# A change to a kernel

A Trainium2 kernel in raw Bass. Each change is traced through the code before it is run; then its result is given, and at the end why.

## The inputs

From the reference program:

~~~python
kernel_name = 'mk_gnn_resnorm_d2_gnn_r8_f34a00'
~~~

The reference program's inputs, by name, type and shape:

~~~text
x: float32 [3125, 1024]
src: int32 [50000]
dst: int32 [50000]
L0_gnn_W: float32 [1024, 1024]
L0_gnn_att_src: float32 [4, 256]
L0_gnn_att_dst: float32 [4, 256]
L0_gnn_bias: float32 [1024]
L1_gnn_rms_w: float32 [1024]
L1_gnn_W_down: float32 [1024, 256]
L1_gnn_Wl: float32 [256, 256]
L1_gnn_Wr: float32 [256, 256]
L1_gnn_att: float32 [4, 64]
L1_gnn_W_up: float32 [256, 1024]
~~~

## The kernel

This version passes the check below. Parts that the changes do not touch are left out, as marked.

~~~python
import concourse.bass as bass
from concourse import mybir
from contextlib import ExitStack
F32 = mybir.dt.float32
I32 = mybir.dt.int32
BF16 = mybir.dt.bfloat16
ALU = mybir.AluOpType
ACT = mybir.ActivationFunctionType
AX = mybir.AxisListType
P = 128
N, E, D, H, C = 3125, 50000, 1024, 4, 256
HID = 256
HD = HID // H
KD = D // P
KH = HID // P
NT = -(-N // P)
# ... lines 17 to 20 left out
NC = -(-E // P)
# ... lines 22 to 24 left out
U = 4
LOWT = BF16
WN = 64
NW = -(-N // WN)
NWP = 2 * NT
T = -(-(NC + NW - 1) // (2 * U)) * 2 * U
MISS = 4096.0
TB = T // NB
NG = T // U
NGC = -(-NC // U)
RINGC = 64
GU = 5
# ... lines 37 to 52 left out
XLW = HID + H
XRW = HID + 2 * H
HS = HD + 2
def wait(eng, sem, value):
    if not isinstance(value, int) or value > 0:
        eng.wait_ge(sem, value)
class Chain:
    def __init__(self, eng, sem, per=0, base=0):
        self.eng, self.sem, self.per, self.base, self.k = eng, sem, per, base, 0
# ... lines 62 to 68 left out
def pipelined(eng, n, stages, ahead=4, ring=2, unroll=1, stops=()):
    last = n + max(lag for lag, _ in stages)
    first = ahead + -ahead % ring
    body = ring * unroll
    count = max(0, (n - first) // body)
    def turns(v0, v1):
        for v in range(v0, min(v1, last)):
            for lag, f in stages:
                t = v - lag
                if 0 <= t < n:
                    f(t, t % ring, t // ring)
    turns(0, first)
    at, end = first, first + count * body
    for stop, act in [*stops, (end, None)]:
        assert at <= stop <= end and (stop - first) % body == 0
        if stop > at:
            with eng.Fori(0, (stop - at) // body) as i:
                for par in range(body):
                    for lag, f in stages:
                        c = at + par - lag
                        f(body * i + c, c % ring, unroll * i + c // ring)
        at = stop
        if act:
            act()
    turns(end, last)
def bc(ap, shape):
    return ap.to_broadcast(shape)
class StepTiles:
    def __init__(self, eng, dtab, name, steps=U, tiles=NT):
        self.eng, self.dtab, self.steps, self.tiles = eng, dtab, steps, tiles
        self.regs = [eng.alloc_register(f"{name}_d{j}") for j in range(steps)]
    def load(self, g):
        self.eng.reg_load(self.regs, self.dtab[0:1, bass.ds(g * self.steps, self.steps)])
        return [self.eng.snap(r, min_val=0, max_val=self.tiles - 1) for r in self.regs]
class PoolGather:
    def __init__(self, pool, rows, bound):
        self.pool, self.bound, self.rows = pool, bound, rows
        pool.reg_mov(bound, rows - 1)
    def wait(self, sem, value):
        if isinstance(value, int) and value <= 0:
            return
        self.pool.wait_ge(sem, value)
        self.pool.reg_alu(self.bound, self.bound, self.rows - 1, ALU.min)
    def rows_of(self, out, table, idx):
        return self.pool.indirect_dma_start(out, None, table, bass.IndirectOffsetOnAxis(ap=idx, axis=0),
                                            bounds_check=self.bound, oob_is_err=False)
ROW = E // 125
EC = -(-E // P)
# ... lines 117 to 119 left out
def order_edges(nc, sem, psum, dst, src, dst_t, src_t, bound, load_weights, arena,
                constants):
    assert KEY_BLOCKS * KEYS == E and ROW * 125 == E
    with ExitStack() as ph:
        def sb(name, shape, dt=F32):
            return ph.enter_context(nc.sbuf_tensor("order_" + name, shape, dt))
# ... lines 126 to 136 left out
        edge = sb("edge", [P, EC])
# ... lines 138 to 245 left out
def gnn_kernel(nc, x, src, dst, w0, att_s, att_d, bias, rms_w, w_down, wl, wr, att1, w_up, out):
    dst_t = nc.dram_tensor("dst_ordered", (E,), I32, kind="Internal").ap()
    src_t = nc.dram_tensor("src_ordered", (E,), I32, kind="Internal").ap()
    edge_t = nc.dram_tensor("edge_table", (T, 4 * P), F32, kind="Internal").ap()
    local_t = nc.dram_tensor("local_dst", (T, P), BF16, kind="Internal").ap()
    low_t = nc.dram_tensor("src_low", (T, P), BF16, kind="Internal").ap()
# ... lines 252 to 258 stand in the diff
        return top.enter_context(nc.semaphore(name))
    setup_sems = []
# ... lines 261 to 266 stand in the diff
        ident = keep("ident", [P, P])
        iotar = keep("iotar", [P, P])
        pidx = keep("pidx", [P, 1])
        ldst = keep("ldst", [P, T])
        wdst = keep("wdst", [P, T])
        isrc = keep("isrc", [P, T], I32)
        csrc = keep("csrc", [P, T], I32)
        isfirst = keep("isfirst", [P, T])
        tabs = keep("tabs", [P, T], I32)
        dtab, wtab, ctab, tick = tabs[0:1, :], tabs[32:33, :], tabs[64:65, :], tabs[96:97, :]
# ... lines 277 to 286 left out
        w_sb = front.enter_context(nc.sbuf_tensor("w0_sb", [P, KD, D], F32))
# ... lines 288 to 296 left out
        s_fetched = sem("p1_fetched")
# ... lines 298 to 311 left out
        with ExitStack() as ph:
            def sb(name, shape, dt=F32):
                return ph.enter_context(nc.sbuf_tensor(name, shape, dt))
# ... lines 315 to 320 left out
            QUADS = [range(q, min(q + GROUPS, NPAIR)) for q in range(0, NPAIR, GROUPS)]
# ... lines 322 to 382 left out
            s_lt = setup_sem("s_ltst")
# ... lines 384 to 391 left out
            s_at = setup_sem("s_at")
            s_all = setup_sem("s_all")
            s_as = setup_sem("s_as")
            s_low = setup_sem("s_low")
            s_lowst = setup_sem("s_lowst")
            def load_weights(sp):
                sp.dma_start(atts, att_s.rearrange("h c -> (h c)").partition_broadcast(P)).then_inc(s_att, 16)
                sp.dma_start(attd, att_d.rearrange("h c -> (h c)").partition_broadcast(P)).then_inc(s_att, 16)
                for k in range(KD):
                    sp.dma_start(w_sb[:, k, :], w0[k * P:(k + 1) * P, :]).then_inc(s_w[k >= W_FIRST], 16)
# ... lines 402 to 461 left out
            with nc.Block() as block:
# ... lines 463 to 543 left out
                def _(pe):
# ... lines 545 to 556 left out
                    def products_a(q):
                        if q == 0:
                            pe.wait_ge(s_wa, 1)
                        tiles = min(2 * QUADS[q][-1] + 2, NT)
# ... lines 561 to 723 left out
        rows = w_sb[:].rearrange("p (g j) n -> p g j n", g=2)
        with ExitStack() as ph:
            def sb(name, shape, dt=F32):
                return ph.enter_context(nc.sbuf_tensor(name, shape, dt))
            xp_st = sb("xp_st", [P, 2, D])
            bias_bc = sb("bias_bc", [P, D])
            lt = sb("lt_bc", [P, GU, U, P], BF16)
            onehot_t = sb("onehot_t", [P, 2, U, P], BF16)
# ... lines 732 to 739 left out
            KEPT = 12
# ... lines 741 to 765 stand in the diff
                with eng.Fori(1, PICK_UNITS // 2) as pair:
# ... lines 767 to 770 left out
            with nc.Block() as block:
# ... lines 772 to 775 left out
                def _(sp):
                    sp.dma_start(bias_bc[:], bias.partition_broadcast(P)).then_inc(s_bias, 16)
                    def store_xp(u, s, m):
                        sp.wait_ge(s_xe, u + 1)
                        sp.dma_start(xp_t[bass.ds(u * P, P), :], xp_st[:, s, :]).then_inc(s_xs[s], 16)
                    pipelined(sp, NT - 1, [(0, store_xp)], 2, 2)
                    sp.wait_ge(s_xe, NT)
# ... lines 783 to 786 left out
                def _(act):
                    def load_low(u, n):
                        wait(act, s_hl, 2 * u + n - 1)
# ... lines 790 to 832 left out
                def _(pe):
                    tiles = StepTiles(pe, dtab, "p1")
# ... lines 835 to 928 left out
                def _(dve):
                    nc.vector.tensor_copy(w9[:, :, 2 * H], isfirst[:])
                    chunks = StepTiles(dve, ctab, "p1_c", U, NGC * U)
                    last_group = dve.alloc_register("p1_last")
                    group_of = dve.alloc_register("p1_last_bounded")
                    def onehots(g, i, s, m):
                        dve.wait_ge(s_lt[i], 16 * m + 16)
                        wait(dve, s_pg, g - 1)
                        nc.vector.tensor_scalar(onehot_t[:, s].rearrange("p j e -> p (j e)"),
                                                lt[:, i].rearrange("p j e -> p (j e)"), pidx[:], None,
                                                ALU.is_equal).then_inc(s_ot, 1)
                    def reduce(g, i, s):
# ... lines 941 to 943 left out
                    def logits(g, i, s, picks):
                        cs = chunks.load(g)
# ... lines 946 to 1089 left out
                    last.then_inc(s_xe, 1)
                    scan.end(link.k)
        with ExitStack() as ph:
            def sb(name, shape, dt=F32):
# ... lines 1094 to 1099 stand in the diff
            s_o = sem("p2_o")
            s_pa = sem("p2_pa")
            s_mm = sem("p2_mm")
            s_acc = sem("p2_acc")
            with nc.Block() as block:
                @block.gpsimd
                def _(pool):
                    nc.gpsimd.memset(acc[:, NU:NT, :], 0.0).then_inc(s_zero, 1)
                    gather = PoolGather(pool, N, bound)
# ... lines 1109 to 1118 left out
                def _(act):
                    def weights(g, s, m):
                        s = s % 2
                        act.wait_ge(s_o, g + 1)
                        for j in range(U):
                            wait(act, s_mm, (g - 2) * U + j + 1)
                            for h in range(H):
                                last = nc.scalar.activation(wone[:, s, j, h, :], onehot[:, s, j, :], ACT.Copy,
                                                            scale=w9[:, bass.ds(g * U + j, 1), h:h + 1].rearrange("p a b -> p (a b)"))
# ... lines 1128 to 1149 left out
                def _(dve):
                    tiles = StepTiles(dve, wtab, "p2", U, NW)
# ... lines 1152 to 1184 left out
        with ExitStack() as ph:
            def sb(name, shape, dt=F32):
                return ph.enter_context(nc.sbuf_tensor(name, shape, dt))
            zn = sb("zn", [P, NT, W9])
            wd = sb("wd", [P, KD, HID])
            rmsw = sb("rmsw", [P, KD])
            wlr = sb("wlr", [P, KH, 2 * XLW])
            att_bc = sb("att_bc", [P, HID])
# ... lines 1193 to 1196 left out
            eps = sb("eps", [P, 2])
            xpt = sb("xpt", [P, 3, D])
            xin = sb("xin5", [P, 3, D])
            g0 = w9[:].rearrange("p t n -> p (t n)")[:, 0:3 * D].rearrange("p (s n) -> p s n", s=3)
            y = sb("y", [P, 3, D])
            xT = sb("xT5", [P, 2, KD, P])
            st = sb("st5", [P, 2, 12])
            mv = sb("mv", [P, 2, 2])
            mark = sb("mark5", [P, 1])
            sd = sb("sd", [P, 2])
            rs = sb("rs", [P, 2, 2])
            ss = sb("ss", [P, 2])
            sr = sb("sr", [P, 2])
            rr = sb("rr", [P, 2])
            hd = sb("hd", [P, 2, HID])
            hT = sb("hT", [P, 2, KH, P])
            xls = sb("xls", [P, 2, XLW])
            tmp2 = sb("tmp52", [P, HID])
            relu_part = sb("relu_part", [P, H])
# ... lines 1216 to 1235 stand in the diff
                    def store_x1(t, s, m):
                        s2, m2, s3, m3 = slots(s, m)
                        order.wait(S["x1"], t + 1)
                        pool.dma_start(x1_t[bass.ds(t * P, P), :], y[:, s3, :]).then_inc(s_x1s[s3], 16)
                    def store_xl(t, s, m):
                        s2, m2, s3, m3 = slots(s, m)
                        order.wait(S["sf"], t + 1)
                        pool.dma_start(xl_t[bass.ds(t * P, P), :], xls[:, s2, 0:XLW]).then_inc(s_xls[s2], 16)
                    pipelined(pool, NT, [(3, store_x1), (6, store_xl)], AHEAD, 6)
                @block.sync
                def _(sp):
                    def load_sums(t, s, m):
                        s2, m2, s3, m3 = slots(s, m)
                        wait(sp, S["mv"], t - 2)
# ... lines 1250 to 1252 left out
                                             accw[WN * a:WN * (a + 1), bass.ds(2 * t + b, 1), :]
                                             .rearrange("p a n -> p (a n)")).then_inc(s_g[s3], 16)
# ... lines 1255 to 1277 stand in the diff
                    for s in range(2):
# ... lines 1279 to 1287 stand in the diff
                            last = nc.scalar.activation(
                                g0[:, s3, h * C:(h + 1) * C], g0[:, s3, h * C:(h + 1) * C], ACT.Copy,
                                scale=rz[:, bass.ds(t, 1), h:h + 1].rearrange("p a n -> p (a n)"))
                        last.then_inc(S["y0"], 1)
                    def deviation(t, s, m):
                        s2, m2, s3, m3 = slots(s, m)
                        act.wait_ge(S["mv"], t + 1)
                        nc.scalar.activation(sd[:, s2:s2 + 1], mv[:, s2, 1:2], ACT.Sqrt, bias=eps[:, 0:1])                          .then_inc(S["sd"], 1)
                    def normalise(t, s, m):
                        s2, m2, s3, m3 = slots(s, m)
                        act.wait_ge(S["rs"], t + 1)
                        nc.scalar.activation(y[:, s3, :], y[:, s3, :], ACT.Identity, bias=rs[:, s2, 1:2],
                                             scale=rs[:, s2, 0:1]).then_inc(S["x1"], 1)
                        act.wait_ge(S["E"], t + 1)
# ... lines 1302 to 1307 stand in the diff
                                             psum[:, 2 * s2:2 * s2 + 2].rearrange("p a b -> p (a b)"),
                                             ACT.Copy).then_inc(S["xT"], 1)
                    def take_hT(t, s, m):
                        s2, m2, s3, m3 = slots(s, m)
                        act.wait_ge(S["ht"], t + 1)
                        wait(act, S["lr"], t - 1)
                        nc.scalar.activation(hT[:, s2].rearrange("p k n -> p (k n)"), psum[:, 5, 0:HID],
                                             ACT.Copy).then_inc(S["hT"], 1)
                    def take_xlr(t, s, m):
                        s2, m2, s3, m3 = slots(s, m)
                        act.wait_ge(S["lr"], t + 1)
                        wait(act, S["sf"], t - 1)
                        wait(act, s_xls[s2], 16 * m2)
                        nc.scalar.activation(xls[:, s2, :], psum[:, 6, 0:XLW], ACT.Copy).then_inc(S["xlr"], 1)
                        nc.scalar.activation(xr[:, bass.ds(t, 1), 0:XLW].rearrange("p a n -> p (a n)"),
                                             psum[:, 7, 0:XLW], ACT.Copy).then_inc(S["xlr"], 1)
                    pipelined(act, NT, [(5, take_hT), (6, take_xlr), (3, normalise), (3, take_xT), (2, deviation),
                                        (0, divide)], AHEAD, 6)
                @block.tensor
                def _(pe):
                    for b in range(2):
                        last = nc.tensor.matmul(psum[WN * b:WN * (b + 1), 0, 0:NT * W9], ident[:, 0:WN],
# ... lines 1330 to 1336 stand in the diff
                        wait(pe, S["xT"], t - 1)
                        for k in range(KD):
                            last = nc.tensor.transpose(psum[:, 2 * s2 + k // 4, (k % 4) * P:(k % 4 + 1) * P],
                                                       y[:, s3, k * P:(k + 1) * P], ident[:])
                        last.then_inc(S["tr"], 1)
# ... lines 1342 to 1347 stand in the diff
                                                    start=(k == 0), stop=(k == KD - 1))
                        last.then_inc(S["hp"], 1)
                    def transposes_h(t, s, m):
                        s2, m2, s3, m3 = slots(s, m)
                        pe.wait_ge(S["hd"], t + 1)
                        wait(pe, S["hT"], t)
                        for k in range(KH):
                            last = nc.tensor.transpose(psum[:, 5, k * P:(k + 1) * P], hd[:, s2, k * P:(k + 1) * P], ident[:])
                        last.then_inc(S["ht"], 1)
                    def left_right(t, s, m):
                        s2, m2, s3, m3 = slots(s, m)
                        pe.wait_ge(S["hT"], t + 1)
                        if isinstance(t, int) and t == 0:
                            pe.wait_ge(S["wd"], 2)
                        wait(pe, S["xlr"], 2 * t)
                        for k in range(KH):
                            nc.tensor.matmul(psum[:, 6, 0:XLW], hT[:, s2, k, :], wlr[:, k, 0:XLW],
                                             start=(k == 0), stop=(k == KH - 1))
                            last = nc.tensor.matmul(psum[:, 7, 0:XLW], hT[:, s2, k, :], wlr[:, k, XLW:2 * XLW],
                                                    start=(k == 0), stop=(k == KH - 1))
                        last.then_inc(S["lr"], 1)
                    pipelined(pe, NT, [(5, transposes_h), (4, down), (3, transposes), (5, left_right)], AHEAD, 6)
                @block.vector
                def _(dve):
                    sums = Chain(dve, sem("n_zc"))
                    dve.wait_ge(S["zt"], 1)
                    sums(nc.vector.tensor_copy(zn[:].rearrange("p t n -> p (t n)"), psum[:, 0, 0:NT * W9]))
# ... lines 1375 to 1387 stand in the diff
                        for k in range(KH):
                            for i in range(2):
                                for h in range(H):
                                    n = (k * 2 + i) * H + h
                                    w_cols = i * XLW + h * HD
                                    last = nc.vector.tensor_tensor_reduce(
                                        out=y[:, 2, n * HD:(n + 1) * HD], in0=wlr[:, k, w_cols:w_cols + HD],
                                        in1=att_lin[:, h * HD:(h + 1) * HD], scale=1.0, scalar=0.0, op0=ALU.mult,
                                        op1=ALU.add, accum_out=wlr[:, k, i * XLW + HID + h:i * XLW + HID + h + 1])
                        last.then_inc(S["wd"], 1)
                    def combine(t, s, m):
                        s2, m2, s3, m3 = slots(s, m)
                        linkB.tile(t)
                        wait(dve, S["tr"], t - 2)
                        wait(dve, s_x1s[s3], 16 * m3)
                        dve.wait_ge(S["y0"], t + 1)
                        dve.wait_ge(s_ld[s3], 32 * m3 + (48 if isinstance(t, int) and t == NT - 1 else 32))
# ... lines 1405 to 1418 left out
                    def factors(t, s, m):
# ... lines 1420 to 1423 left out
                        nc.vector.tensor_scalar(rs[:, s2, 1:2], mv[:, s2, 0:1], rs[:, s2, 0:1], -1.0, ALU.mult, ALU.mult)                            .then_inc(S["rs"], 1)
                        nc.vector.tensor_scalar(ss[:, s2:s2 + 1], mv[:, s2, 1:2], rs[:, s2, 0:1], rs[:, s2, 0:1],
                                                ALU.mult, ALU.mult).then_inc(S["E"], 1)
                    def rms(t, s, m):
                        s2, m2, s3, m3 = slots(s, m)
                        dve.wait_ge(S["sr"], t + 1)
                        nc.vector.reciprocal(rr[:, s2:s2 + 1], sr[:, s2:s2 + 1]).then_inc(S["rr"], 1)
                    def scale_h(t, s, m):
                        s2, m2, s3, m3 = slots(s, m)
                        dve.wait_ge(S["hp"], t + 1)
                        dve.wait_ge(S["rr"], t + 1)
                        wait(dve, S["ht"], t - 1)
                        nc.vector.tensor_scalar(hd[:, s2, :], psum[:, 4, 0:HID], rr[:, s2:s2 + 1], None, ALU.mult)                            .then_inc(S["hd"], 1)
                    linkS = Chain(dve, sem("n_sfc"), 3)
                    def self_logit(t, s, m):
# ... lines 1439 to 1441 left out
                        dve.wait_ge(S["xlr"], 2 * t + 2)
                        wait(dve, S["sf"], t)
                        linkS(nc.vector.tensor_tensor(tmp2[:], xls[:, s2, 0:HID], xrt[:, 0:HID], ALU.add))
                        nc.vector.tensor_tensor(both[:], xls[:, s2, HID:XLW], xrt[:, HID:XLW], ALU.add)
                        linkS(nc.vector.scalar_tensor_tensor(out=tmp2[:], in0=tmp2[:], scalar=0.0, in1=att_relu[:],
                                                             op0=ALU.max, op1=ALU.mult))
# ... lines 1448 to 1454 stand in the diff
        scan_buf = scan_rows.enter_context(nc.sbuf_tensor("scan_buf", [P, 4 * SCAN], F32))
        v, sv, fw, bw = (scan_buf[0:TB, i * SCAN:(i + 1) * SCAN].rearrange("p (b h e) -> p b h e", b=NB, h=H) for i in range(4))
# ... lines 1457 to 1459 left out
        with ExitStack() as ph:
            def sb(name, shape, dt=F32):
                return ph.enter_context(nc.sbuf_tensor(name, shape, dt))
# ... lines 1463 to 1475 stand in the diff
            s_fetched, s_ot, s_pg, s_pr, s_sc, s_pd, s_pt, s_lg = (
                sem("q_" + n) for n in "fetched ot pg pr sc pd pt lg".split())
            PE_STOPS = [n + 3 + -(n + 3) % 4 for n in block_end]
            OLDEST = (NW - 1) // U
            with nc.Block() as block:
                @block.gpsimd
                def _(pool):
                    gather = PoolGather(pool, N, bound)
                    for g in range(NGC + 2):
                        if g >= 2:
                            gather.wait(s_r[g % 2], 64 * (g // 2))
                            gather.wait(s_fetched, g - 2)
                            nc.gpsimd.memset(tick[:, g - 2:g - 1], 0).then_inc(s_fetched, 1)
                        if g < NGC:
                            old = g - RINGC // U
                            if old >= 0:
                                gather.wait(s_xe[(old + OLDEST) % 4], 64 * ((old + OLDEST) // 4 + 1))
                                gather.wait(s_pg, old + OLDEST + 1)
                            for c in range(g * U, (g + 1) * U):
# ... lines 1495 to 1557 stand in the diff
                        for j in range(U):
                            nc.tensor.matmul(psum[:, 4 * s2 + j, 0:XRW], onehot_t[:, s2, j, :],
                                             xr[:, bass.ds(ds[j], 1), :].rearrange("p a n -> p (a n)"),
                                             start=True, stop=False)
                        pe.wait_ge(s_fetched, done)
                        for j in range(U):
                            last = nc.tensor.matmul(psum[:, 4 * s2 + j, 0:XLW], ident[:],
                                                    rows[:, bass.ds(ss[j], 1), :].rearrange("p a n -> p (a n)"),
                                                    start=False, stop=True)
                        last.then_inc(s_pg, 1)
                    def transpose_logits(b):
                        pe.wait_ge(s_lg, block_end[b])
# ... lines 1570 to 1577 left out
                    pipelined(pe, NG, [(0, group)], 12, unroll=2,
# ... lines 1579 to 1593 stand in the diff
                        nc.vector.scalar_tensor_tensor(out=prod[:, s], in0=psum[:, 4 * s:4 * s + 4, 0:HID], scalar=0.0,
                                                       in1=bc(att_relu[:].unsqueeze(1), [P, U, HID]),
# ... lines 1596 to 1598 left out
                                                op=ALU.add, axis=AX.X).then_inc(s_pt, 1)
# ... lines 1600 to 1605 stand in the diff
                        nc.vector.tensor_tensor(v[:, b].rearrange("p (k h) e -> p k h e", k=2),
# ... lines 1607 to 1616 left out
                    def join(b):
# ... lines 1618 to 1629 stand in the diff
        wu = accf[:, SUMS0 + 2 * SUMS:][:, 0:KH * D].rearrange("p (k n) -> p k n", k=KH)
        xl_in = accf[:, 0:NWP * P].rearrange("p (w n) -> p w n", n=P)
        x1_in = accf[:, NT * D - 2 * D:].rearrange("p (s n) -> p s n", s=2)
        assert SUMS0 + 2 * SUMS + KH * D <= NT * D - 2 * D
        s_last = [sem("f_" + n) for n in ("wu", "xl")]
        s_x1 = [sem(f"f_x1{i}") for i in range(2)]
        with ExitStack() as ph:
            def sb(name, shape, dt=F32):
# ... lines 1638 to 1644 stand in the diff
                             xe_t.rearrange("(g a) p n -> g a p n", a=2)[bass.ds(g, 1)]
# ... lines 1646 to 1664 left out
            s_o, s_mp, s_ma, s_mm, s_acc = (sem("r_" + n) for n in "o mp ma mm acc".split())
# ... lines 1666 to 1669 left out
            with nc.Block() as block:
                @block.sync
                def _(sp):
                    def load(g, s, m):
                        if isinstance(g, int) and g < FIRST:
                            return
                        wait(sp, s_ma, (g - 2) * U2)
                        wait(sp, s_mp, g - 2)
                        load_rows(sp, g, s)
# ... lines 1679 to 1693 left out
                def _(act):
                    def weights(g, s, m):
# ... lines 1696 to 1701 left out
                        for j in range(U2):
                            for h in range(POOL_HEADS, H):
                                last = nc.scalar.activation(
                                    msg[:, s, j, h, 0:HD], rows[:, r, j, h * HD:(h + 1) * HD], ACT.Copy,
                                    scale=w9[:, bass.ds(g * U2 + j, 1), h:h + 1].rearrange("p a b -> p (a b)"))
# ... lines 1707 to 1730 left out
                def _(dve):
                    tiles = StepTiles(dve, wtab, "r1", U4, NW)
# ... lines 1733 to 1759 left out
        with ExitStack() as ph:
            def sb(name, shape, dt=F32):
                return ph.enter_context(nc.sbuf_tensor(name, shape, dt))
# ... lines 1763 to 1765 left out
            eps = sb("eps9", [P, 1])
# ... lines 1767 to 1771 left out
            mv = sb("mv9", [P, 2, 2])
            mark = sb("mark9", [P, 1])
            sd = sb("sd9", [P, 2])
            rs = sb("rs9", [P, 2, 2])
            F = {n: sem("f_" + n) for n in "z eps zc own_w own_e own g tr gT up s mv sd D rs o".split()}
            s_out = [sem(f"f_out{i}") for i in range(2)]
            AHEAD = 8
            with nc.Block() as block:
# ... lines 1780 to 1817 left out
                def _(act):
# ... lines 1819 to 1840 left out
                    def normalise(t, s, m):
                        act.wait_ge(F["rs"], t + 1)
                        wait(act, s_out[s], 16 * m)
                        nc.scalar.activation(o[:, s, :], y[:, s, :], ACT.Identity, bias=rs[:, s, 1:2],
                                             scale=rs[:, s, 0:1]).then_inc(F["o"], 1)
# ... lines 1846 to 1917 left out
        def sb(name, shape, dt=F32):
            return ph.enter_context(nc.sbuf_tensor(f"{tag}_{name}", shape, dt))
# ... lines 1920 to 2032 left out
def kernel(**inputs):
# ... lines 2034 to 2039 left out
    for name in _INS:
        a = np.ascontiguousarray(inputs[name])
        arrays["in_" + name] = a
        args.append(nc.dram_tensor("in_" + name, a.shape, mybir.dt.from_np(a.dtype), kind="ExternalInput").ap())
# ... lines 2044 to 2047 left out
~~~

## The check

Each version is built for the chip and then run in the instruction-level simulator with its race detector on. The run must end, and the outputs must be finite and agree with the reference within bounds. A version can fail by a data race, a semaphore race, a deadlock, NaN or inf, wrong values, a read of memory that it has not written, or a refusal by the build. The simulator fills memory that was never written with NaN and refuses most reads of bytes that still belong to an earlier tile.

## Change 1, to the kernel above

~~~diff
--- before.py
+++ after.py
@@ -252,7 +252,7 @@
     as_t = nc.dram_tensor("a_src_table", (NP, H), F32, kind="Internal").ap()
     xp_t = nc.dram_tensor("xp_table", ((NT - 1) * P + WN, D), F32, kind="Internal").ap()
     x1_t = nc.dram_tensor("x1_table", (NP, D), F32, kind="Internal").ap()
-    xe_t = nc.dram_tensor("edge_rows", (NG, P, U * XLW), F32, kind="Internal").ap()
+    xe_t = nc.dram_tensor("edge_rows", (NG, P, U * HID), F32, kind="Internal").ap()
     xl_t = nc.dram_tensor("xl_table", (NP, XLW), F32, kind="Internal").ap()
     top = ExitStack()
     def sem(name):
@@ -261,6 +261,10 @@
     def setup_sem(name):
         setup_sems.append(nc.alloc_semaphore(name=name))
         return setup_sems[-1]
+    first_sems = []
+    def first_sem(name):
+        first_sems.append(nc.alloc_semaphore(name=name))
+        return first_sems[-1]
     with top:
         def keep(name, shape, dt=F32):
             return top.enter_context(nc.sbuf_tensor(name, shape, dt))
@@ -741,25 +745,25 @@
             v, sv, fw, bw = (acc[0:TB, KEPT + 2 * i:KEPT + 2 * i + 2, :].rearrange("p t (b h e) -> p (t b) h e", b=2, h=H)
                              for i in range(4))
             assert NB == 4 and KEPT + 8 < NU and GU * NU == NG
-            s_bias = sem("p1_bias")
+            nc.clear_and_free_semaphores(setup_sems)
+            s_bias = first_sem("p1_bias")
             s_xe = sem("p1_xe")
             s_xs = [sem(f"p1_xs{i}") for i in range(2)]
-            s_lt = [sem(f"p1_lt{i}") for i in range(GU)]
-            s_low = [sem(f"p1_low{i}") for i in range(2)]
-            s_ot = sem("p1_ot")
-            s_pg = sem("p1_pg")
-            s_at = sem("p1_at")
-            s_es = sem("p1_es")
-            s_lg = sem("p1_lg")
-            s_hl = sem("p1_onehot_low")
-            s_hp = sem("p1_looked_up")
-            s_hm = sem("p1_chosen")
-            s_hd = sem("p1_picked")
+            s_lt = [first_sem(f"p1_lt{i}") for i in range(GU)]
+            s_low = [first_sem(f"p1_low{i}") for i in range(2)]
+            s_ot = first_sem("p1_ot")
+            s_pg = first_sem("p1_pg")
+            s_at = first_sem("p1_at")
+            s_es = first_sem("p1_es")
+            s_lg = first_sem("p1_lg")
+            s_hl = first_sem("p1_onehot_low")
+            s_hp = first_sem("p1_looked_up")
+            s_hm = first_sem("p1_chosen")
+            s_hd = first_sem("p1_picked")
             s_vd = sem("scan_v")
             s_ts = sem("scan_self")
             s_wv = sem("scan_wv")
             s_ws = sem("scan_ws")
-            nc.clear_and_free_semaphores(setup_sems)
             def pairs(eng, unit):
                 for u in range(2):
                     unit(u, u, u)
@@ -1094,6 +1098,7 @@
                 return ph.enter_context(nc.sbuf_tensor(name, shape, dt))
             rows_c = sb("rows0_c", [P, 1, U, D])
             slots = [rows[:, 0], rows[:, 1], rows_c[:, 0]]
+            nc.clear_and_free_semaphores(first_sems)
             onehot = sb("onehot0", [P, 2, U, WN])
             wone = sb("wone", [P, 2, U, H, WN])
             accw = acc[:].rearrange("p t (w n) -> p (t w) n", w=2)
@@ -1216,20 +1221,19 @@
             both = sb("both", [P, H])
             att_lin = w9[:].rearrange("p t n -> p (t n)")[:, 3 * D:3 * D + HID]
             att_relu = sb("att_relu", [P, HID])
-            names = "ldw clr zt z wd y0 B mv sd D rs x1 E sr rr tr xT hp hd ht hT lr xlr sf att".split()
+            names = "ldw ldd clr zt z wd y0 B mv sd D rs x1 E sr rr tr xT hp hd ht hT lr xlr sf att".split()
             S = {n: sem("n_" + n) for n in names}
             s_ld = [sem(f"n_ld{i}") for i in range(3)]
             s_g = [sem(f"n_g{i}") for i in range(3)]
             s_x1s = [sem(f"n_x1s{i}") for i in range(3)]
             s_xls = [sem(f"n_xls{i}") for i in range(2)]
-            N_LDW = 3 + KH * 2
+            N_LDW = 1 + KH * 2
             AHEAD = 12
             def slots(s, m):
                 return s % 2, 3 * m + s // 2, s % 3, 2 * m + s // 3
             with nc.Block() as block:
                 @block.gpsimd
                 def _(pool):
-                    nc.gpsimd.memset(xin[:], 0.0).then_inc(S["clr"], 1)
                     nc.gpsimd.memset(eps[:, 0:1], LN_EPS).then_inc(S["clr"], 1)
                     nc.gpsimd.memset(eps[:, 1:2], RMS_EPS).then_inc(S["clr"], 1)
                     order = PoolGather(pool, N, bound)
@@ -1255,23 +1259,17 @@
                     def load(t, s, m):
                         s2, m2, s3, m3 = slots(s, m)
                         wait(sp, S["mv"], t - 2)
-                        if isinstance(t, int) and t == 0:
-                            sp.wait_ge(S["clr"], 1)
                         rows, xp_rows = (N_LAST, WN) if isinstance(t, int) and t == NT - 1 else (P, P)
                         sp.dma_start(xpt[0:xp_rows, s3, :], xp_t[bass.ds(t * P, xp_rows), :]).then_inc(s_ld[s3], 16)
                         for r0, r1 in LAST_PARTS if rows == N_LAST else ((0, P),):
                             sp.dma_start(xin[r0:r1, s3, :], x[bass.ds(t * P + r0, r1 - r0), :]).then_inc(s_ld[s3], 16)
-                    def load_weights(t, s, m):
-                        if not isinstance(t, int) or t:
+                    def load_down(t, s, m):
+                        if not isinstance(t, int) or t != 1:
                             return
                         with nc.allow_non_contiguous_dma(reason="rms weights by rows of W_down, once"):
-                            sp.dma_start(rmsw[:], rms_w.rearrange("(k p) -> p k", p=P)).then_inc(S["ldw"], 16)
-                        sp.dma_start(wd[:], w_down.rearrange("(k p) n -> p k n", p=P)).then_inc(S["ldw"], 16)
-                        sp.dma_start(att_bc[:], att1.rearrange("h c -> (h c)").partition_broadcast(P)).then_inc(S["ldw"], 16)
-                        for k in range(KH):
-                            sp.dma_start(wlr[:, k, 0:HID], wl[k * P:(k + 1) * P, :]).then_inc(S["ldw"], 16)
-                            sp.dma_start(wlr[:, k, XLW:XLW + HID], wr[k * P:(k + 1) * P, :]).then_inc(S["ldw"], 16)
-                    pipelined(sp, NT, [(0, load_sums), (0, load), (0, load_weights)],
+                            sp.dma_start(rmsw[:], rms_w.rearrange("(k p) -> p k", p=P)).then_inc(S["ldd"], 16)
+                        sp.dma_start(wd[:], w_down.rearrange("(k p) n -> p k n", p=P)).then_inc(S["ldd"], 16)
+                    pipelined(sp, NT, [(0, load_sums), (0, load), (0, load_down)],
                               AHEAD, 6)
                     for s in range(3):
                         sp.wait_ge(s_x1s[s], 16 * ((NT + 2 - s) // 3))
@@ -1279,9 +1277,18 @@
                         sp.wait_ge(s_xls[s], 16 * ((NT + 1 - s) // 2))
                 @block.scalar
                 def _(act):
+                    act.dma_start(att_bc[:], att1.rearrange("h c -> (h c)").partition_broadcast(P)).then_inc(S["ldw"], 16)
+                    for k in range(KH):
+                        act.dma_start(wlr[:, k, 0:HID], wl[k * P:(k + 1) * P, :]).then_inc(S["ldw"], 16)
+                        act.dma_start(wlr[:, k, XLW:XLW + HID], wr[k * P:(k + 1) * P, :]).then_inc(S["ldw"], 16)
+                    act.wait_ge(S["clr"], 2)
+                    nc.scalar.activation(sd[:, 0:1], eps[:, 0:1], ACT.Sqrt)
                     act.wait_ge(S["z"], 1)
-                    act.wait_ge(S["clr"], 3)
                     def divide(t, s, m):
+                        if isinstance(t, int) and t == 2:
+                            return
+                        scale_sums(t, s, m)
+                    def scale_sums(t, s, m):
                         s2, m2, s3, m3 = slots(s, m)
                         act.wait_ge(s_g[s3], 64 * m3 + 64)
                         for h in range(H):
@@ -1302,6 +1309,8 @@
                         nc.scalar.activation(sr[:, s2:s2 + 1], ss[:, s2:s2 + 1], ACT.Sqrt, bias=eps[:, 1:2])                          .then_inc(S["sr"], 1)
                     def take_xT(t, s, m):
                         s2, m2, s3, m3 = slots(s, m)
+                        if isinstance(t, int) and t == 0:
+                            scale_sums(2, 2, 0)
                         act.wait_ge(S["tr"], t + 1)
                         wait(act, S["hp"], t - 1)
                         nc.scalar.activation(xT[:, s2].rearrange("p k n -> p (k n)"),
@@ -1330,7 +1339,6 @@
                                                 zacc[:, b::2, :], start=True, stop=True)
                     last.then_inc(S["zt"], 1)
                     pe.wait_ge(S["z"], 1)
-                    pe.wait_ge(S["wd"], 1)
                     def transposes(t, s, m):
                         s2, m2, s3, m3 = slots(s, m)
                         pe.wait_ge(S["x1"], t + 1)
@@ -1342,6 +1350,8 @@
                     def down(t, s, m):
                         s2, m2, s3, m3 = slots(s, m)
                         pe.wait_ge(S["xT"], t + 1)
+                        if isinstance(t, int) and t == 0:
+                            pe.wait_ge(S["wd"], 1)
                         wait(pe, S["hd"], t)
                         for k in range(KD):
                             last = nc.tensor.matmul(psum[:, 4, 0:HID], xT[:, s2, k, :], wd[:, k, :],
@@ -1375,13 +1385,17 @@
                     divisor(nc, sums, zn[:], noself, wself, rz, sw, 0.0).then_inc(S["z"], 1)
                     linkB = Chain(dve, S["B"], 3)
                     linkD = Chain(dve, S["D"], 1)
+                    def prepare_down(t, s, m):
+                        if not isinstance(t, int) or t != 0:
+                            return
+                        dve.wait_ge(S["ldd"], 32)
+                        for k in range(KD):
+                            last = nc.vector.tensor_scalar(wd[:, k, :], wd[:, k, :], rmsw[:, k:k + 1], None, ALU.mult)
+                        last.then_inc(S["wd"], 1)
                     def prepare(t, s, m):
                         if not isinstance(t, int) or t != 1:
                             return
                         dve.wait_ge(S["ldw"], 16 * N_LDW)
-                        for k in range(KD):
-                            last = nc.vector.tensor_scalar(wd[:, k, :], wd[:, k, :], rmsw[:, k:k + 1], None, ALU.mult)
-                        last.then_inc(S["wd"], 1)
                         nc.vector.tensor_scalar(att_lin, att_bc[:], SLOPE, None, ALU.mult)
                         nc.vector.tensor_scalar(att_relu[:], att_bc[:], 1.0 - SLOPE, None, ALU.mult).then_inc(S["att"], 1)
                         dve.wait_ge(S["att"], 1)
@@ -1448,7 +1462,7 @@
                         linkS(nc.vector.tensor_reduce(out=relu_part[:], in_=tmp2[:].rearrange("p (h c) -> p h c", h=H),
                                                       op=ALU.add, axis=AX.X))
                         nc.vector.tensor_tensor(xrt[:, XLW:XRW], relu_part[:], both[:], ALU.add).then_inc(S["sf"], 1)
-                    pipelined(dve, NT, [(3, factors), (2, combine), (2, prepare), (4, scale_h), (6, self_logit), (3, rms)],
+                    pipelined(dve, NT, [(3, factors), (3, prepare_down), (2, combine), (2, prepare), (4, scale_h), (6, self_logit), (3, rms)],
                               AHEAD, 6)
         SCAN = NB * H * P
         scan_rows = top.enter_context(ExitStack())
@@ -1463,13 +1477,19 @@
             LTR = 4
             att_bc = sb("att_bc6", [P, HID])
             lt = sb("lt6", [P, LTR, U, P], BF16)
+            gtab = sb("gtab6", [1, NG, 3 * U], I32)
             onehot_t = sb("onehot_t6", [P, 2, U, P])
+            away = sb("away6", [P, U * P])
+            edge = sb("edge6", [P, 2])
             assert NT * D - RINGC * XLW >= NT * XRW
             rows = accf[:, NT * D - RINGC * XLW:NT * D].rearrange("p (c n) -> p c n", n=XLW)
             prod = sb("prod6", [P, 2, U, HID])
             part = sb("part6", [P, 2, U, H])
             att_relu = sb("att_relu6", [P, HID])
             s_att = sem("q_att")
+            s_ab = sem("q_ab")
+            s_edge = sem("q_edge")
+            s_tab = sem("q_tab")
             s_lt = [sem(f"q_lt{i}") for i in range(LTR)]
             s_r = [sem(f"q_r{i}") for i in range(2)]
             s_xe = [sem(f"q_xe{i}") for i in range(4)]
@@ -1495,63 +1515,56 @@
                                 gather.rows_of(rows[:, c % RINGC, :], xl_t, csrc[:, c:c + 1]).then_inc(s_r[g % 2], 16)
                 @block.sync
                 def _(sp):
-                    chunks = StepTiles(sp, ctab, "q1_s", U, NGC * U)
-                    slot = [sp.alloc_register(f"q1_sslot{j}") for j in range(U)]
-                    last_group = sp.alloc_register("q1_slast")
-                    group_of = sp.alloc_register("q1_slast_bounded")
-                    def store_rows(g, s, m):
-                        cs = chunks.load(g)
-                        for j in range(U):
-                            sp.reg_alu(slot[j], chunks.regs[j], RINGC - 1, ALU.bitwise_and)
-                        ss = [sp.snap(r, min_val=0, max_val=RINGC - 1) for r in slot]
-                        sp.reg_alu(last_group, chunks.regs[U - 1], 2, ALU.logical_shift_right)
-                        sp.reg_alu(group_of, last_group, 0, ALU.max)
-                        sp.wait_ge(s_fetched, sp.snap(group_of, min_val=0, max_val=NGC - 1) + 1)
-                        wait(sp, s_xe[s], 64 * m)
-                        for j in range(U):
-                            sp.dma_start(xe_t[bass.ds(g, 1), :, j * XLW:(j + 1) * XLW].rearrange("a p n -> p (a n)"),
-                                         rows[:, bass.ds(ss[j], 1), :].rearrange("p a n -> p (a n)")).then_inc(s_xe[s], 16)
-                    pipelined(sp, NG, [(0, store_rows)], 4, 4)
+                    def load(g, s, m):
+                        wait(sp, s_ot, g - (LTR - 1))
+                        sp.dma_start(lt[:, s].rearrange("p j e -> p (j e)"),
+                                     local_t[bass.ds(g * U, U), :].rearrange("j e -> (j e)").partition_broadcast(P))\
+                          .then_inc(s_lt[s], 16)
+                    pipelined(sp, NG, [(0, load)], 4, 4)
                     for i in range(4):
                         sp.wait_ge(s_xe[i], 64 * (-(-(NG - i) // 4)))
                 @block.scalar
                 def _(act):
                     act.dma_start(att_bc[:], att1.rearrange("h c -> (h c)").partition_broadcast(P)).then_inc(s_att, 16)
-                    def load(g, s, m):
-                        wait(act, s_ot, g - (LTR - 1))
-                        act.dma_start(lt[:, s].rearrange("p j e -> p (j e)"),
-                                      local_t[bass.ds(g * U, U), :].rearrange("j e -> (j e)").partition_broadcast(P))\
-                           .then_inc(s_lt[s], 16)
-                    def next_load(g, s, m):
-                        if not isinstance(g, int) or g >= LTR:
-                            load(g, s, m)
+                    entry = [act.alloc_register(f"q1_s{j}") for j in range(U)]
+                    act.wait_ge(s_tab, 1)
+                    def store_rows(g, s, m):
+                        act.reg_load(entry, gtab[0:1, bass.ds(g, 1), U:2 * U].rearrange("p a n -> p (a n)"))
+                        ss = [act.snap(r, min_val=0, max_val=RINGC - 1) for r in entry]
+                        wait(act, s_xe[s], 64 * m)
+                        for j in range(U):
+                            act.dma_start(xe_t[bass.ds(g, 1), :, j * HID:(j + 1) * HID].rearrange("a p n -> p (a n)"),
+                                          rows[:, bass.ds(ss[j], 1), 0:HID].rearrange("p a n -> p (a n)")).then_inc(s_xe[s], 16)
                     def self_logits(g, s, m):
                         s2 = s % 2
                         act.wait_ge(s_pg, g + 1)
                         nc.scalar.activation(w9[:, bass.ds(g * U, U), 0:2 * H], psum[:, 4 * s2:4 * s2 + 4, HID:XRW],
                                              ACT.Copy).then_inc(s_sc, 1)
-                    for g in range(LTR):
-                        load(g, g, 0)
+                    def onehots(g, s, m):
+                        act.wait_ge(s_lt[s], 16 * m + 16)
+                        wait(act, s_ot, g)
+                        nc.scalar.activation(away[:], lt[:, s].rearrange("p j e -> p (j e)"), ACT.Abs,
+                                             bias=edge[:, 0:1]).then_inc(s_ab, 1)
+                        act.wait_ge(s_ab, g + 1)
+                        wait(act, s_pg, g - 1)
+                        nc.scalar.activation(onehot_t[:, s % 2].rearrange("p j e -> p (j e)"), away[:], ACT.Relu,
+                                             bias=edge[:, 1:2], scale=-1.0).then_inc(s_ot, 1)
+                    act.wait_ge(s_edge, 2)
                     def take_self(b):
                         act.wait_ge(scan["t1"], scan.base["t1"] + b + 1)
                         nc.scalar.activation(sv[:, b].rearrange("p (k h) e -> p k (h e)", k=2), psum[0:TB, 2:4, 0:2 * P], ACT.Copy).then_inc(scan["sv"], 1)
-                    pipelined(act, NG, [(0, next_load), (LTR, self_logits)], 2 * LTR, LTR,
+                    pipelined(act, NG, [(LTR, self_logits), (LTR, store_rows), (2, onehots)], 2 * LTR, LTR,
                               stops=[(n + LTR, lambda b=b: take_self(b)) for b, n in enumerate(PE_STOPS)])
                 @block.tensor
                 def _(pe):
-                    tiles = StepTiles(pe, dtab, "q1")
-                    chunks = StepTiles(pe, ctab, "q1_c", U, NGC * U)
-                    slot = [pe.alloc_register(f"q1_slot{j}") for j in range(U)]
-                    last_group = pe.alloc_register("q1_last")
+                    entry = [pe.alloc_register(f"q1_{j}") for j in range(2 * U + 1)]
+                    pe.wait_ge(s_tab, 1)
                     group_of = pe.alloc_register("q1_last_bounded")
                     def group(g, s2, m):
-                        ds = tiles.load(g)
-                        cs = chunks.load(g)
-                        for j in range(U):
-                            pe.reg_alu(slot[j], chunks.regs[j], RINGC - 1, ALU.bitwise_and)
-                        ss = [pe.snap(r, min_val=0, max_val=RINGC - 1) for r in slot]
-                        pe.reg_alu(last_group, chunks.regs[U - 1], 2, ALU.logical_shift_right)
-                        pe.reg_alu(group_of, last_group, 0, ALU.max)
+                        pe.reg_load(entry, gtab[0:1, bass.ds(g, 1), 0:2 * U + 1].rearrange("p a n -> p (a n)"))
+                        ds = [pe.snap(r, min_val=0, max_val=NT - 1) for r in entry[:U]]
+                        ss = [pe.snap(r, min_val=0, max_val=RINGC - 1) for r in entry[U:2 * U]]
+                        pe.reg_alu(group_of, entry[2 * U], 0, ALU.max)
                         done = pe.snap(group_of, min_val=0, max_val=NGC - 1) + 1
                         pe.wait_ge(s_ot, g + 1)
                         wait(pe, s_pd, g - 1)
@@ -1579,15 +1592,6 @@
                               stops=[(n, lambda b=b: transpose_logits(b)) for b, n in enumerate(PE_STOPS)])
                 @block.vector
                 def _(dve):
-                    def onehots(g, s, m):
-                        dve.wait_ge(s_lt[s], 16 * m + 16)
-                        wait(dve, s_pg, g - 1)
-                        nc.vector.tensor_scalar(onehot_t[:, s % 2].rearrange("p j e -> p (j e)"),
-                                                lt[:, s].rearrange("p j e -> p (j e)"), pidx[:], None,
-                                                ALU.is_equal).then_inc(s_ot, 1)
-                    def next_onehots(g, s, m):
-                        if not isinstance(g, int) or g >= 2:
-                            onehots(g, s, m)
                     def reduce(g, s, m):
                         s = s % 2
                         dve.wait_ge(s_sc, g + 1)
@@ -1600,6 +1604,12 @@
                         dve.wait_ge(s_pt, g + 1)
                         logits = w9[:, bass.ds(g * U, U), 0:H]
                         nc.vector.tensor_tensor(logits, logits, part[:, s], ALU.add).then_inc(s_lg, 1)
+                    nc.vector.tensor_copy(gtab[:, :, 0:U], dtab.rearrange("p (g j) -> p g j", j=U))
+                    nc.vector.tensor_scalar(gtab[:, :, U:2 * U], ctab.rearrange("p (g j) -> p g j", j=U), RINGC - 1, None,
+                                            ALU.bitwise_and)
+                    nc.vector.tensor_scalar(gtab[:, :, 2 * U:2 * U + 1],
+                                            ctab.rearrange("p (g j) -> p g j", j=U)[:, :, U - 1:U], 2, None,
+                                            ALU.logical_shift_right).then_inc(s_tab, 1)
                     link = Chain(dve, sem("l1_scan_chain"))
                     def take_logits(b):
                         dve.wait_ge(scan["t1"], scan.base["t1"] + b + 1)
@@ -1618,12 +1628,12 @@
                         link(nc.vector.tensor_tensor(fw[:, b], fw[:, b], bw[:, b], ALU.max))
                         dve.wait_ge(scan["sv"], scan.base["sv"] + b + 1)
                         link(nc.vector.tensor_tensor(fw[:, b], fw[:, b], sv[:, b], ALU.max))
-                    for g in range(2):
-                        onehots(g, g, 0)
+                    nc.vector.tensor_scalar(edge[:, 0:1], pidx[:], -1.0, None, ALU.mult).then_inc(s_edge, 1)
+                    nc.vector.memset(edge[:, 1:2], 1.0).then_inc(s_edge, 1)
                     dve.wait_ge(s_att, 16)
                     nc.vector.tensor_scalar(att_relu[:], att_bc[:], 1.0 - SLOPE, None, ALU.mult).then_inc(s_pr, 1)
                     dve.wait_ge(s_pr, 1)
-                    pipelined(dve, NG, [(0, next_onehots), (1, reduce)], 4, LTR,
+                    pipelined(dve, NG, [(1, reduce)], 4, LTR,
                               stops=[stop for b, n in enumerate(PE_STOPS) for stop in (
                                   (n, lambda b=b: take_logits(b)), (n + 4, lambda b=b: scan_heads(b, 0)),
                                   (n + 8, lambda b=b: scan_heads(b, 2)), (n + 12, lambda b=b: join(b)))])
@@ -1638,7 +1648,7 @@
                 return ph.enter_context(nc.sbuf_tensor(name, shape, dt))
             U2 = 2 * U
             NG2 = T // U2
-            rows = sb("rows8", [P, 3, U2, XLW])
+            rows = sb("rows8", [P, 3, U2, HID])
             s_r = [sem(f"r_r{i}") for i in range(3)]
             def load_rows(sp, g, s):
                 sp.dma_start(rows[:, s].rearrange("p (a j) n -> p a (j n)", a=2),
~~~

### Trace

1. Hunks in order.
- `xe_t` narrows from `U * XLW` to `U * HID` columns.
- A `first_sems` list appears. The clear of `setup_sems` moves above the p1 allocations; most p1 semaphores join the new list, which is cleared after the p1 block.
- Phase 5: the `xin` memset goes and `clr` now counts 2. New `ldd`; `N_LDW` is 1+KH*2. Weight DMAs split between SP and ACT; a spare Sqrt writes `sd`. Tile 2's divide moves into `take_xT(0)`. `prepare_down` is split out and PE's `wd` wait moves to `down(0)`.
- Phase 6: `gtab`, `away`, `edge`, and semaphores `ab`, `edge`, `tab`. `lt` loads move to SP, row stores and one-hots to ACT, and table arithmetic to DVE.
- `rows8` narrows to HID.

2. Is `xe_t` consistent? Four slices `j * HID:(j + 1) * HID` fill U*HID = 1024 columns. The reader lands in `rows[:, s].rearrange("p (a j) n -> p a (j n)", a=2)`, which is [P, 2, 1024]. The printed consumer takes `h * HD:(h + 1) * HD`, at most 256. Sizes agree; the left-out consumers are not visible.

3. Are `first_sems` still wanted later? s_xe, s_xs, s_vd, s_ts, s_wv and s_ws stay with `sem`. The later s_ot, s_pg, s_lt and s_lg are redefined as `q_` names, and p2 uses p2_ names. No printed line waits on a freed one. The other question is the clear itself: p1 semaphores may now take ids cleared immediately before, and `sp.dma_start(bias_bc...).then_inc(s_bias, 16)` comes early in the block. Previously the p1 names were allocated before the free. Whether the clear is fenced against the other engines is in no printed line, and the Trainium skill does not say. This remains a risk without a shown failure.

4. Does the missing `xin` memset leave unwritten reads? NT = 25 and N = 3125, so the last tile has 53 rows. Tile 24 uses slot 24%3 = 0, which tile 0 filled on all 128 partitions, with tile 21 the last full load. Rows 53..127 are therefore finite stale x. They go to table rows at or above N, and gathers use `PoolGather(pool, N, bound)`. The WAR on slot 0 is held by `wait(sp, S["mv"], t - 2)`: at t=24, mv≥22 covers tile 21. `clr` now gets two increments, and ACT waits for 2.

5. Weight counts. ACT issues att_bc plus 2*KH = 4 DMAs: 5*16 = 80, and `prepare` waits 16*5. SP issues rmsw and wd at t=1 for `ldd` = 32, which `prepare_down` waits on. DVE at v=3 runs factors(0), prepare_down(0), combine(1), prepare(1), so wd reaches 1 then 2. PE's down(0) at v=4 waits 1, and left_right(0) at v=5 waits 2. SP reaches t=1 with mv waits of at most 0, so no cycle arises. The scratch `y[:, 2, ...]` is written at v=3, before combine(2) at v=4.

6. The spare Sqrt writes sd[:, 0:1] with no increment; does it race deviation(0)? Later on the ACT FIFO, divide(0) increments y0; combine waits y0≥1 and leads to mv, for which deviation waits. Ordered.

7. Tile 2's divide. ACT order is divide(0), divide(1), then at v=3 normalise(0), `scale_sums(2, 2, 0)`, tr wait, deviation(1), divide(3). y0 therefore counts tiles 0, 1, 2, 3. scale_sums(2) waits s_g[2]≥64, loaded without needing mv. normalise(0) needs rs from factors(0) at DVE v=3, ahead of combine(2). With AHEAD 12, t=2 is a Python int exactly once. Closed.

8. `gtab` dimensions: NC = 391, NW = 49, T = 440, NG = 110, hence [1, 110, 12] int32, 5280 bytes. Copies from partitions 0 and 64 to 0 each start on a quadrant and have one input. `bitwise_and` with 63 and a shift by 2 are raw-bit forms on int32, exact as the Trainium skill's page on DVE scalar operands describes raw-bit mode. The last write increments s_tab; the earlier two precede it on the FIFO. PE loads 9 registers, ACT 4, each after `wait_ge(s_tab, 1)`. A nine-register load is longer than the printed four; no printed limit forbids it. The added 7.2 KiB sits beside acc 100 KiB, scan_buf 32 KiB, prod 8 KiB, w9 about 15.5 KiB and tables; the exact sum is not available.

9. One-hot arithmetic. edge[:,0] = -p and edge[:,1] = 1. Abs(lt - p), then Relu(1 - away), gives 1 for equality and 0 for any other integer. Abs and relu are cheap table functions. `away` is written after s_ot≥g (its previous reader done) and read after s_ab≥g+1. edge is guarded by `act.wait_ge(s_edge, 2)`.

10. Slots. onehot_t slot g%2 waits s_pg≥g-1, so group g-2 is consumed. lt slot g%4: SP waits s_ot≥g-3, so onehots(g-4) has read it. For g=0..3 there is no wait; g=4 waits 1; g=109 waits 106. s_lt waits 16m+16 with one DMA per turn.

11. Does `store_rows` lack its fetched wait? It follows self_logits(g), which waits s_pg≥g+1. PE increments s_pg only after `pe.wait_ge(s_fetched, done)`, so the gathered rows are ordered transitively. Reuse: Pool for g waits s_xe for g-16+12 = g-4, fully counted at 64 per group, since `wait(act, s_xe[s], 64 * m)` keeps groups apart.

12. Cycle over the ring? Signalling fetched(g) needs Pool past iteration g+1, thus store(g-3), done at ACT v=g+1. PE group(g) needs onehots(g), at v=g+2, after self_logits(g-2), which needs only PE group g-2. PE's `s_pd` wait g-1 needs DVE on g-2 and so ACT self_logits(g-2), also ahead. The first trips hold too: v=2 does onehots(0), v=4 self_logits(0). No cycle.

13. Stops. ACT's stop is n+4: self_logits reach n-1 and onehots n+1. The latter waits s_pg≥n, which PE meets before its stop n. take_self then needs t1 from PE, whose transpose needs s_lg of block_end, at most n-3; DVE at its stop n has reduced to n-2. join(b) at n+12 needs sv, after reduce(n+10) has s_sc = n+11 from ACT v=n+14, past take_self. SP's final s_xe waits total 64 per group. Closed.

14. Weighing: no fault follows from printed lines. The riskiest new access is ACT's read of `rows[:, bass.ds(ss[j], 1), 0:HID]`, closed by s_pg behind `pe.wait_ge(s_fetched, done)`. Residual doubts are the fence of the moved clear and the nine-register load. The forecast is that the version should pass.

Verdict before the run: it passes the check (chance of passing: 75 in 100).

### Result

The version failed with a semaphore race.

~~~text
SemaphoreRace: SP (I-2177) increments semaphore 104:p1_bias from 0 to 16 but is not ordered after Pool (I-1636), which cleared it: on hardware the increment may land before that and be discarded.
~~~

## Trying a fix

Step 3 named this: `p1_bias`, semaphore 104, took an id that Pool's I-1636 clears, and SP's I-2177 is unfenced. Each clear must follow its block's printed allocations, keeping recycled ids for later blocks. The `first_sems` clear before `p2_o` makes the same slip; both move.

~~~diff
--- before.py
+++ after.py
@@ -746,5 +746,4 @@
                              for i in range(4))
             assert NB == 4 and KEPT + 8 < NU and GU * NU == NG
-            nc.clear_and_free_semaphores(setup_sems)
             s_bias = first_sem("p1_bias")
             s_xe = sem("p1_xe")
@@ -765,4 +764,5 @@
             s_wv = sem("scan_wv")
             s_ws = sem("scan_ws")
+            nc.clear_and_free_semaphores(setup_sems)
             def pairs(eng, unit):
                 for u in range(2):
@@ -1099,5 +1099,4 @@
             rows_c = sb("rows0_c", [P, 1, U, D])
             slots = [rows[:, 0], rows[:, 1], rows_c[:, 0]]
-            nc.clear_and_free_semaphores(first_sems)
             onehot = sb("onehot0", [P, 2, U, WN])
             wone = sb("wone", [P, 2, U, H, WN])
@@ -1107,4 +1106,5 @@
             s_mm = sem("p2_mm")
             s_acc = sem("p2_acc")
+            nc.clear_and_free_semaphores(first_sems)
             with nc.Block() as block:
                 @block.gpsimd
~~~

The p1 names no longer take ids cleared just before their block, as in the passing kernel, and the four p2 names avoid ids from the second clear. The semaphore peak in p1 returns to the earlier count, and `first_sems` still frees ids for the later phases. A semaphore allocated inside a left-out part of the p2 block could still take a fresh id, and phases 5 and 6 have not yet been reached by the run, so a hidden fault remains possible. Chance of passing: 77 in 100.

The patched version passed the check.

The run confirms that the reported race is gone; the patched version was not run on a chip. Keeping the reset ids from the block's printed names cures the fault and gives up only the early reuse of `setup_sems` ids in p1 and of `first_sems` ids in p2. Later blocks may still take the reset ids; the check found their increments in order. No run tested the `first_sems` hunks alone, so that slip is not proven. "Each clear must follow" is too strong: a fence after the clear would also order the increments.

## Why change 1 failed

The rule comes from the message: an increment has to be ordered after the clear of its semaphore, or it may be discarded. Before the change, the printed p1 names were allocated while the setup ids were still held.

A chip could meet this fault. The Trainium skill's architecture page says that engines have their own streams and meet only through semaphores. A consumer waiting for a discarded 16 would hang.

The trace in hindsight. Step 3 reached the place, but closed with "a risk without a shown failure", and step 14 forecast a pass over it.

Step 3 found no printed fence and named the increment, but did not put the two together. The printed SP body begins with that DMA and has no wait before it, and no printed line between the clear and the block joins the engines. The move of the clear above the allocations was itself the warning. A missing fence should have counted as the finding.

Step 3 also dismissed the later names too quickly. "p2_ names" are distinct as names, but in the failing version `s_o`, `s_pa`, `s_mm` and `s_acc` are allocated after `nc.clear_and_free_semaphores(first_sems)` and may take its ids. The patched version mends that order too. The counts in steps 5, 11 and 12 hold on a recount.

To carry over. When a change clears and frees semaphores before allocating new ones, treat each new name as possibly a cleared id. Look for a wait or barrier that orders each new name's first increment by another engine after the clear; distinct names prove nothing.
